# A change to a kernel

A Trainium2 kernel in raw Bass. Each change is traced through the code before it is run; then its result is given, and at the end why.

## The inputs

From the reference program:

~~~python
kernel_name = 'mk_adj_ffn_d1_adj_256_64fb1c'
~~~

The reference program's inputs, by name, type and shape:

~~~text
x: float32 [8, 2048, 256]
adj: int32 [8, 2048, 2048]
L0_gnn_W: float32 [512, 256]
L0_gnn_b: float32 [256]
L0_ffn_W_fx: float32 [512, 256]
L0_ffn_b_fx: float32 [512]
L0_ffn_W_x: float32 [512, 256]
L0_ffn_b_x: float32 [512]
L0_ffn_W_slice: float32 [64, 64]
L0_ffn_b_slice: float32 [64]
L0_ffn_temperature: float32 [1, 8, 1, 1]
L0_ffn_hy_in_w: float32 [1168, 512]
L0_ffn_hy_conv_w: float32 [640, 3]
L0_ffn_hy_conv_b: float32 [640]
L0_ffn_hy_dt_bias: float32 [8]
L0_ffn_hy_A_log: float32 [8]
L0_ffn_hy_D: float32 [8]
L0_ffn_hy_fcD_w: float32 [8, 512]
L0_ffn_hy_norm_w: float32 [512]
L0_ffn_hy_out_w: float32 [512, 512]
L0_ffn_out_w: float32 [256, 512]
L0_ffn_out_b: float32 [256]
~~~

## The kernel

This version passes the check below. Parts that the changes do not touch are left out, as marked.

~~~python
from contextlib import ExitStack
import concourse.bass as bass
from concourse import mybir
F32 = mybir.dt.float32
BF16 = mybir.dt.bfloat16
I32 = mybir.dt.int32
U32 = mybir.dt.uint32
ALU = mybir.AluOpType
ACT = mybir.ActivationFunctionType
AX_X = mybir.AxisListType.X
P = 128
B, N, C = 8, 2048, 256
H, HP, G = 8, 64, 64
DI = H * HP
NS = 64
CONV = DI + 2 * NS
K3 = 3
S = 25
TILES = N // P
PAIRS = TILES // 2
SEG = 8
NSEG = N // SEG
CAND = S + 1
TOP = 32
ROWS = N + 1
LN_EPS = 1e-5
BIG = 3.0e38
TOTAL = B * TILES
MIX_PAIRS = 5
LAG = TILES + 2 * MIX_PAIRS
CHUNK = 4
CATCH_UP = TOTAL - 6
PER_SLOT = 3
def adj_ffn(nc, x, adj, gnn_w, gnn_b, wfx_t, b_fx, w_x, b_x, wslice_t, b_slice, temperature,
# ... lines 35 to 38 left out
    tables = [nc.dram_tensor(f"normed_table{j}", (ROWS, C), F32, kind="Internal").ap() for j in range(2)]
    x2_rows = nc.dram_tensor("x2_rows", (B * N, C), F32, kind="Internal").ap()
    turned = nc.dram_tensor("turned_weights", (B * N, DI), F32, kind="Internal").ap()
    with ExitStack() as ctx:
        def sb(name, shape, dt=F32):
            return ctx.enter_context(nc.sbuf_tensor("sb_" + name, shape, dt))
        def sem(name):
            return ctx.enter_context(nc.semaphore(name))
        bank = [ctx.enter_context(nc.psum_tensor(f"bank{i}", [P, 512], F32)) for i in range(8)]
        ident = sb("ident", [P, P])
        ones = sb("ones", [P, P])
# ... lines 50 to 63 left out
        wg_b, bout = bias_rows[64:65, 0:C], bias_rows[64:65, C:2 * C]
# ... lines 65 to 80 left out
        w_out = sb("w_out", [P, 4, C])
# ... lines 82 to 97 left out
        h_t = sb("h_t", [P, 4, P])
# ... lines 99 to 146 left out
        ot_pair = sb("ot_pair", [P, 4, P])
        mix = sb("mix", [P, 4, C])
# ... lines 149 to 185 left out
        indices_ready = sem("indices_ready")
# ... lines 187 to 189 left out
        normed_ready = sem("normed_ready")
        h_psum = sem("h_psum")
        h_ready = sem("h_ready")
        gnn_psum = sem("gnn_psum")
        xn_free = sem("xn_free")
# ... lines 195 to 203 left out
        bits_psum = sem("bits_psum")
        keys_ready = sem("keys_ready")
        norm_used = sem("norm_used")
        exp_ready = sem("exp_ready")
# ... lines 208 to 210 left out
        final_psum = sem("final_psum")
        out_ready = sem("out_ready")
        sums_psum = sem("sums_psum")
        sums_copied = sem("sums_copied")
        slices_psum = sem("slices_psum")
        u_ready = sem("u_ready")
        ut_psum = sem("ut_psum")
        ut_ready = sem("ut_ready")
        v_psum = sem("v_psum")
        zdt_psum = sem("zdt_psum")
        z_used = sem("z_used")
        scanned = sem("scanned")
        xs_copied = sem("xs_copied")
        mix3_psum = sem("mix3_psum")
        mix_half = sem("mix_half")
        v3_ready = sem("v3_ready")
        softplus_parts = sem("softplus_parts")
        log_decay_ready = sem("log_decay_ready")
        decay_ready = sem("decay_ready")
        conv_psum = sem("conv_psum")
        conv_exp = sem("conv_exp")
        xbc_ready = sem("xbc_ready")
        spread_psum = sem("spread_psum")
        spread_copied = sem("spread_copied")
# ... lines 235 to 244 left out
        mix_psum = sem("mix_psum")
        mix_ready = sem("mix_ready")
        N_WEIGHTS = 20
        N_SLICE_LOADS = 7
        block = ctx.enter_context(nc.Block())
        def exists(m):
            return not isinstance(m, int) or 0 <= m < TOTAL
        def pairs(eng, b, start, pair, *flags):
            if start < PAIRS - 3:
                with eng.Fori(start, PAIRS - 2) as i:
                    pair(b, i, 1, *flags)
            else:
                pair(b, start, 1, *flags)
            pair(b, PAIRS - 2, 2, *flags)
            pair(b, PAIRS - 1, 0, *flags)
        def over_batches(eng, pair):
            pair(0, 0, 1, False, False)
            pairs(eng, 0, 1, pair, False, False)
            for i in range(MIX_PAIRS):
                pair(1, i, 1, False, True)
            pairs(eng, 1, MIX_PAIRS, pair, True, False)
            with eng.Fori(2, B - 1) as b:
                for i in range(MIX_PAIRS):
                    pair(b, i, 1, True, True)
                pairs(eng, b, MIX_PAIRS, pair, True, False)
            for i in range(PAIRS):
                pair(B - 1, i, 0, True, i < MIX_PAIRS)
# ... lines 272 to 285 left out
        def to_finish(n, p, s):
            if isinstance(n, int) and n >= CATCH_UP:
                start = CATCH_UP - LAG + PER_SLOT * (n - CATCH_UP)
                return [(m, m % 2, m // 2) for m in range(start, min(start + PER_SLOT, TOTAL - TILES))]
            return [(n - LAG, s, p - LAG // 2)]
        LAST_BANKS = (7, 5, 4, 3)
        def to_normalise(p, s, prepare):
            if prepare == 2:
                return [(slot, p + PAIRS + s) for slot in range(2)]
            return [(s, p + PAIRS)] if prepare else []
        @block.sync
        def _(sp):
# ... lines 298 to 306 left out
            def load_adjacency(m):
                sp.wait_ge(adj_used, m)
                sp.dma_start(adj_t[:, :], adj_rows[m * P:(m + 1) * P, :]).then_inc(adj_landed, 16)
# ... lines 310 to 345 left out
            ):
                sp.dma_start(dst, src).then_inc(weights_landed, 16)
            for m in range(3, 6):
                load_adjacency(m)
            sp.wait_ge(first_table_stored, 16 * TILES // CHUNK)
            def load_to_finish(m, s, loads):
                sp.wait_ge(final_psum, m + 1)
                sp.wait_ge(swt_stored[s], 16 * loads + 16)
                sp.dma_start(sw_cur[:, s, :], turned[bass.ds(m * P, P), :]).then_inc(swcur_landed[s], 16)
                sp.wait_ge(out_ready, m + 1)
                sp.wait_ge(x2_stored[s], 16 * loads + 16)
                sp.dma_start(x2_back[:, s, :], x2_rows[bass.ds(m * P, P), :]).then_inc(x2_landed[s], 16)
            def store_finished(m, s):
                sp.wait_ge(out_ready, m + 3)
                sp.dma_start(out_rows[bass.ds(m * P, P), :], out_t[:, s, :]).then_inc(out_stored[s], 16)
            def pair(b, i, prepare, finish, own):
                p = b * PAIRS + i
                for s in range(2):
# ... lines 364 to 376 left out
                    for slot, q in to_normalise(p, s, prepare):
                        sp.wait_ge(normed_ready, 2 * q + slot - 1)
                        sp.dma_start(ln_x[:, slot, :], x_rows[bass.ds((2 * q + slot) * P, P), :]
                                     ).then_inc(lnx_landed[slot], 16)
                    for slot, q in to_normalise(p, s, prepare):
                        row = (2 * i + s if prepare == 1 else 2 * (i + s) + slot) * P
                        sp.wait_ge(normed_ready, 2 * q + slot + 1)
                        sp.dma_start(tables[1 - own][bass.ds(row, P), :], ln_out[:, slot, :]
                                     ).then_inc(table_stored[slot], 16)
                    sp.wait_ge(x2_ready, n + 1)
                    sp.dma_start(x2_rows[bass.ds(n * P, P), :], x2[:, s, :]).then_inc(x2_stored[s], 16)
# ... lines 388 to 392 left out
            over_batches_by_table(sp, pair)
            sp.wait_ge(gather_free, TOTAL + 2)
            for s in range(2):
                sp.wait_ge(swt_stored[s], 16 * (TOTAL // 2 + 1))
                sp.wait_ge(x2_stored[s], 16 * (TOTAL // 2 + 1))
            for k in range(TILES // CHUNK):
                rows = slice((TOTAL - TILES + k * CHUNK) * P, (TOTAL - TILES + (k + 1) * CHUNK) * P)
# ... lines 400 to 402 left out
            for q in range(PAIRS):
                m = TOTAL - TILES + 2 * q
                sp.wait_ge(out_ready, m + 4)
                sp.dma_start(out_rows[m * P:(m + 2) * P, :].rearrange("(m p) c -> p m c", p=P),
                             last_x2[:, 2 * q:2 * q + 2, :]).then_inc(last_stored, 16)
            sp.wait_ge(last_stored, 16 * PAIRS)
            for s in range(2):
                sp.wait_ge(out_stored[s], 16 * ((TOTAL - TILES) // 2 + 1))
                sp.wait_ge(table_stored[s], 16 * (TOTAL // 2 + 1))
            sp.wait_ge(zero_rows_stored, 32)
        @block.gpsimd
        def _(pool):
            steps = [0]
            def stepped(ins):
                steps[0] += 1
                ins.then_inc(const_step, 1)
            def wait_steps():
                pool.wait_ge(const_step, steps[0])
# ... lines 421 to 438 left out
            def diagonal(view, base, pattern, fill=1.0):
                stepped(pool.affine_select(out=view, in_=view, compare_op=ALU.not_equal, fill=fill, base=base,
                                           pattern=pattern, channel_multiplier=1))
# ... lines 442 to 458 left out
            pool.wait_ge(first_table_stored, 16 * TILES // CHUNK)
            def pair(b, i, prepare, finish, own):
                p = b * PAIRS + i
                for s in range(2):
# ... lines 463 to 473 left out
            over_batches_by_table(pool, pair)
        @block.vector
        def _(v):
            def make_keys(m):
                v.wait_ge(bits_psum, m + 1)
                v.scalar_tensor_tensor(out=keys[:, :], in0=bank[7][:, C:2 * C], scalar=0.0, in1=seg_base[:, :],
                                       op0=ALU.is_gt, op1=ALU.mult)
                v.drain()
                v.tensor_tensor(keys[:, :], keys[:, :], bank[7][:, C:2 * C], ALU.add).then_inc(keys_ready, 1)
            def top32(*jobs):
                for r in range(TOP // 8):
                    v.drain()
                    for best, values, reach in jobs:
                        v.max(best[:, 8 * r:8 * r + 8], values[:, 0:reach[r]])
                    if r < TOP // 8 - 1:
                        v.drain()
                        for best, values, reach in jobs:
                            part = values[:, 0:reach[r]]
                            v.match_replace(part, best[:, 8 * r:8 * r + 8], part, 0.0)
            by_segment = (top_keys, keys[:, :], [NSEG] * (TOP // 8))
            by_column = (first, cand[:, :, :].rearrange("p s e -> p (s e)"),
                         [min(8 * (r + 1), CAND) * SEG for r in range(TOP // 8)])
            def unpack_segments():
                v.drain()
                v.tensor_copy(top_int[:, :], top_keys[:, :])
                v.drain()
                v.tensor_scalar(top_base[:, :], top_int[:, :], 5, 0xFFF8, ALU.logical_shift_right, ALU.bitwise_and)
                v.tensor_tensor(cand_bit[:, :, :], top_int[:, 0:CAND].unsqueeze(2).to_broadcast([P, CAND, SEG]),
                                bit_mask[:, :].unsqueeze(1).to_broadcast([P, CAND, SEG]), ALU.bitwise_and)
                v.drain()
                v.tensor_tensor(cand[:, :, :], top_base[:, 0:CAND].unsqueeze(2).to_broadcast([P, CAND, SEG]),
                                bit_index[:, :].unsqueeze(1).to_broadcast([P, CAND, SEG]), ALU.subtract)
                v.drain()
                v.scalar_tensor_tensor(out=cand[:, :, :].rearrange("p s e -> p (s e)"),
                                       in0=cand_bit[:, :, :].rearrange("p s e -> p (s e)"), scalar=0.0,
                                       in1=cand[:, :, :].rearrange("p s e -> p (s e)"),
                                       op0=ALU.is_gt, op1=ALU.mult)
            def table_indices(s):
                v.tensor_scalar(indices[:, s, 0:S], first[:, 0:S], -1.0, float(N), ALU.mult, ALU.add
                                ).then_inc(indices_ready, 1)
            def maximum_floor(s):
                v.tensor_scalar(floor[:, s:s + 1], first[:, S:S + 1], 0.0, -BIG, ALU.is_gt, ALU.mult)
# ... lines 516 to 525 left out
            v.sem_inc(swt_kept, 2)
            v.sem_inc(out_ready, 2)
            v.sem_inc(norm_used, 2)
            for s in range(2):
# ... lines 530 to 544 left out
            v.wait_ge(first_rstd_ready, 1)
            for m in range(TILES):
                last = v.tensor_scalar(first_x[:, m, :], first_x[:, m, :], first_mv[:, m, 0:1], first_rstd[:, m:m + 1],
                                       ALU.subtract, ALU.mult)
                if m % CHUNK == CHUNK - 1:
                    last.then_inc(first_normed, 1)
            v.wait_ge(consts_ready, 1)
            for m in range(4):
                make_keys(m)
                top32(by_segment)
                unpack_segments()
                if m < 3:
                    top32(by_column)
                if m < 2:
                    v.drain()
                    table_indices(m)
                    maximum_floor(m)
            v.wait_ge(slices_landed, 16 * N_SLICE_LOADS)
            v.tensor_scalar(rtemp[:, :], rtemp[:, :], 1e-6, None, ALU.max)
            v.drain()
            v.reciprocal(rtemp[:, :], rtemp[:, :])
            v.drain()
# ... lines 567 to 576 left out
            v.tensor_scalar(neg_a[:, :], neg_a[:, :], 88.0, None, ALU.min).then_inc(a_log_capped, 1)
            v.tensor_scalar(bout, bout, 1.0 / H, None, ALU.mult)
            for k in range(4):
                v.tensor_scalar(w_hyout[:, k, :], w_hyout[:, k, :], normw[:, k:k + 1], None, ALU.mult)
# ... lines 581 to 584 left out
            def finish_tile(m, s, q):
                v.wait_ge(x2_landed[s], 16 * (q + 1))
                v.wait_ge(out_stored[s], 16 * (q + 1))
                v.wait_ge(final_psum, m + 3)
                v.tensor_tensor(out_t[:, s, :], x2_back[:, s, :], bank[7][:, 0:C], ALU.add).then_inc(out_ready, 1)
            def head_maxima(m):
                v.wait_ge(logits_psum, m + 1)
                v.tensor_reduce(head_neg[:, :], bank[5][:, :].rearrange("p (h g) -> p h g", h=H), AX_X, ALU.max,
                                negate=True).then_inc(max_ready, 1)
            def slice_weights(m):
                v.wait_ge(exp_ready, m + 1)
                v.reciprocal(head_rec[:, :], head_sum[:, :])
                v.drain()
                v.tensor_tensor(sw[:, :].rearrange("p (h g) -> p h g", h=H),
                                expo[:, :].rearrange("p (h g) -> p h g", h=H),
                                head_rec[:, :].unsqueeze(2).to_broadcast([P, H, G]), ALU.mult
                                ).then_inc(sw_ready, 1)
            def add_norm(m, s):
                v.wait_ge(swt_kept, m + 3)
                v.tensor_tensor(norm_sum[:, :], norm_sum[:, :], norm_part[:, s, :], ALU.add).then_inc(norm_used, 1)
            def pair(b, i, prepare, finish, mixing):
                p = b * PAIRS + i
                for s in range(2):
                    n = 2 * p + s
                    v.wait_ge(rows_gathered[s], 16 * S * (p + 1))
                    if exists(n + 2):
                        table_indices(s)
                    v.tensor_reduce(agg[:, :], gathered[:, s, :].rearrange("p (k c) -> p c k", k=S), AX_X, ALU.max
                                    ).then_inc(gather_free, 1)
                    v.drain()
                    v.tensor_scalar(agg_f[:, :], agg[:, :], floor[:, s:s + 1], None, ALU.max).then_inc(agg_ready, 1)
                    ending = to_finish(n, p, s) if finish else []
                    for m, slot, q in ending:
                        finish_tile(m, slot, q)
                    if exists(n - 2):
                        add_norm(n - 2, s)
                    if mixing:
                        mix_steps(b, i, s, 0)
                    if exists(n - 1):
                        head_maxima(n - 1)
                    if exists(n + 4):
                        make_keys(n + 4)
                    if exists(n + 2):
                        maximum_floor(s)
                    if exists(n + 4):
                        top32(by_segment, by_column)
                    elif exists(n + 3):
                        top32(by_column)
                    if mixing:
                        mix_steps(b, i, s, 1)
                    if exists(n - 1):
                        slice_weights(n - 1)
                    v.wait_ge(x_landed[s], 16 * (p + 1))
                    v.wait_ge(x2_stored[s], 16 * (p + 1))
                    v.wait_ge(gnn_psum, n + 1)
                    v.scalar_tensor_tensor(out=x2[:, s, :], in0=bank[4][:, 0:C], scalar=0.0, in1=x_t[:, s, :],
                                           op0=ALU.max, op1=ALU.add).then_inc(x2_ready, 1)
                    v.drain()
                    v.bn_stats(stats2[:, :], x2[:, s, :]).then_inc(x_free, 1)
                    v.drain()
                    v.bn_aggr(mv2[:, :], stats2[:, :]).then_inc(ln2_var_ready, 1)
                    if exists(n + 4):
                        unpack_segments()
                    if mixing:
                        mix_steps(b, i, s, 2)
            def copy_sums(done):
                v.drain()
                v.tensor_copy(snorm[:, :], norm_sum[:, :])
                v.drain()
                v.memset(norm_sum[:, :], 0.0)
                v.wait_ge(sums_psum, done)
                v.tensor_copy(tok_sum[:, 1, :], bank[1][:, :]).then_inc(sums_copied, 1)
            def slice_tokens(done):
                by_head = "p (h c) -> p h c"
                v.wait_ge(slices_psum, done)
                v.tensor_scalar(den[:, :], bank[6][0:G, 0:H], 1e-5, None, ALU.add)
                v.tensor_tensor(u[:, :].rearrange(by_head, h=H), bfx[:, :].rearrange(by_head, h=H),
                                bank[6][0:G, 0:H].unsqueeze(2).to_broadcast([G, H, HP]), ALU.mult)
                v.drain()
                v.reciprocal(rden[:, :], den[:, :])
                v.tensor_tensor(u[:, :], u[:, :], bank[2][0:G, :], ALU.add)
                v.drain()
                v.tensor_tensor(u[:, :].rearrange(by_head, h=H), u[:, :].rearrange(by_head, h=H),
                                rden[:, :].unsqueeze(2).to_broadcast([G, H, HP]), ALU.mult).then_inc(u_ready, 1)
            def conv_taps(done):
                v.wait_ge(v_psum, done)
                taps = conv_bc[:, :].rearrange("p (c k) -> p k c", k=K3)
                for k in range(K3):
                    v.tensor_tensor(v3[:, k, 0:DI], bank[2][0:G, :], taps[:, k, 0:DI], ALU.mult)
                    last = v.tensor_tensor(v3[:, k, DI:CONV], bank[6][0:G, 0:2 * NS], taps[:, k, DI:CONV], ALU.mult)
                last.then_inc(v3_ready, 1)
# ... lines 676 to 689 left out
            def conv_silu(done):
                v.wait_ge(conv_exp, done)
                for part, conv in ((slice(DI, CONV), bank[6][:, 0:2 * NS]), (slice(0, DI), prod)):
                    v.tensor_scalar(xbc[:, part], xbc[:, part], 1.0, None, ALU.add)
                    v.drain()
                    v.reciprocal(xbc[:, part], xbc[:, part])
                    v.drain()
                    last = v.tensor_tensor(xbc[:, part], xbc[:, part], conv, ALU.mult)
                    if part.start == DI:
                        last.then_inc(xbc_ready, 1)
                v.drain()
            def scan_decays(done):
                v.wait_ge(spread_psum, done)
                v.tensor_tensor_scan(prod, bank[2][:, :], delta[:, :, :].rearrange("p h t -> p (h t)"),
                                     0.0, ALU.mult, ALU.add).then_inc(scanned, 1)
# ... lines 705 to 730 left out
            def divide_by_root(done):
                v.wait_ge(rs_ready, done)
                v.tensor_scalar(yg, yg, rs[:, 1:2], None, ALU.mult).then_inc(yg_ready, 1)
            def pair_outputs(done):
                v.wait_ge(ot_psum, done)
                ot = bank[2][:, 0:4 * G].rearrange("p (m g) -> p m g", m=4)
                v.tensor_copy(ot_pair[0:G, :, 0:G], ot[0:G])
                v.tensor_copy(ot_pair[G:P, :, G:P], ot[G:P]).then_inc(ot_ready, 1)
            def keep_mix(done):
                v.wait_ge(mix_psum, done)
                v.tensor_copy(mix[:, 2, :], bank[6][:, 0:C])
                v.wait_ge(mix3_psum, done)
                v.tensor_copy(mix[:, 3, :], bank[2][:, 0:C]).then_inc(mix_ready, 1)
            steps = {(1, 0): (copy_sums,), (1, 2): (slice_tokens,), (2, 2): (conv_taps,), (4, 0): (decays,),
                     (5, 0): (conv_silu,), (5, 2): (scan_decays,), (6, 1): (mixing_weights,), (7, 0): (gate,),
                     (7, 1): (divide_by_root,), (8, 1): (pair_outputs,), (9, 2): (keep_mix,)}
            def mix_steps(b, i, s, point):
                for step in steps.get((2 * i + s, point), ()):
                    step(b)
            over_batches(v, pair)
            head_maxima(TOTAL - 1)
            slice_weights(TOTAL - 1)
            add_norm(TOTAL - 2, 0)
            v.drain()
            add_norm(TOTAL - 1, 1)
            for at in sorted(steps):
                for step in steps[at]:
                    step(B)
            v.drain()
            for j in range(TILES):
                if j % CHUNK == 0:
                    v.wait_ge(last_landed[j // CHUNK], 32)
                v.wait_ge(final_psum, TOTAL - TILES + j + 3)
                v.tensor_tensor(last_x2[:, j, :], last_x2[:, j, :], bank[LAST_BANKS[j % 4]][:, 0:C], ALU.add
                                ).then_inc(out_ready, 1)
        @block.scalar
        def _(act):
            def normalise(dst, src, mv, part, ready):
                nc.scalar.activation(part[:, 0:1], mv[:, 1:2], ACT.Ln, bias=eps_col[:, 0:1])
                nc.scalar.activation(part[:, 2:3], mv[:, 0:1], ACT.Copy, scale=-1.0)
                act.drain()
                nc.scalar.activation(part[:, 1:2], part[:, 0:1], ACT.Exp, scale=-0.5)
                act.drain()
                nc.scalar.activation(part[:, 3:4], part[:, 2:3], ACT.Identity, scale=part[:, 1:2])
                act.drain()
                nc.scalar.activation(dst, src, ACT.Identity, scale=part[:, 1:2], bias=part[:, 3:4]
                                     ).then_inc(ready, 1)
            def normalise1(m, s, q):
                act.wait_ge(table_stored[s], 16 * (q + 1))
                act.wait_ge(lnx_landed[s], 16 * (q + 1))
                nc.scalar.activation(ln_out[:, s, :], ln_x[:, s, :], ACT.Copy, accum_out=moments1[:, 0:1])
                act.drain()
                nc.scalar.activation(moments1[:, 1:2], moments1[:, 0:1], ACT.Copy, scale=-1.0 / C)
                act.drain()
                nc.scalar.activation(ln_out[:, s, :], ln_x[:, s, :], ACT.Square, bias=moments1[:, 1:2],
                                     accum_out=moments1[:, 2:3])
                act.drain()
                nc.scalar.activation(rstd1[:, 0:1], moments1[:, 2:3], ACT.Ln, scale=1.0 / C, bias=eps_col[:, 0:1])
                act.drain()
                nc.scalar.activation(rstd1[:, 1:2], rstd1[:, 0:1], ACT.Exp, scale=-0.5)
                act.drain()
                nc.scalar.activation(rstd1[:, 3:4], moments1[:, 1:2], ACT.Identity, scale=rstd1[:, 1:2])
                act.drain()
                nc.scalar.activation(ln_out[:, s, :], ln_x[:, s, :], ACT.Identity, scale=rstd1[:, 1:2],
                                     bias=rstd1[:, 3:4]).then_inc(normed_ready, 1)
            def make_mask(m):
                act.wait_ge(adj_landed, 16 * (m + 1))
                if not isinstance(m, int) or m > 0:
                    act.wait_ge(bits_psum, m)
                nc.scalar.activation(mask[:, :, :], adj_t[:, :].rearrange("p (g e) -> p e g", e=SEG), ACT.Sign
                                     ).then_inc(adj_used, 1)
                act.drain()
                nc.scalar.activation(mask[:, :, :], mask[:, :, :], ACT.Square).then_inc(masked, 1)
            def exponentials(m):
                act.wait_ge(max_ready, m + 1)
                for h in range(H):
                    cols = slice(h * G, (h + 1) * G)
                    last = nc.scalar.activation(expo[:, cols], bank[5][:, cols], ACT.Exp, bias=head_neg[:, h:h + 1],
                                                accum_out=head_sum[:, h:h + 1])
                last.then_inc(exp_ready, 1)
            def keep_turned(m, s, q):
                act.wait_ge(swt_stored[s], 16 * (q + 1))
                act.wait_ge(norm_used, m + 1)
                act.wait_ge(swt_psum, m + 1)
                for k in range(4):
                    cols = slice(k * P, (k + 1) * P)
                    last = nc.scalar.activation(swt_out[:, s, cols], bank[3][:, cols], ACT.Copy,
                                                accum_out=norm_part[:, s, k:k + 1])
                last.then_inc(swt_kept, 1)
                act.wait_ge(swt_kept, m + 3)
                act.dma_start(turned[bass.ds(m * P, P), :], swt_out[:, s, :]).then_inc(swt_stored[s], 16)
# ... lines 822 to 826 left out
            nc.scalar.activation(first_rstd, first_rstd, ACT.Exp, scale=-0.5).then_inc(first_rstd_ready, 1)
            for m in range(5):
                make_mask(m)
            act.wait_ge(a_log_capped, 1)
            nc.scalar.activation(neg_a[:, :], neg_a[:, :], ACT.Exp).then_inc(neg_a_ready, 1)
            def pair(b, i, prepare, finish, mixing):
                p = b * PAIRS + i
                for s in range(2):
                    n = 2 * p + s
                    if mixing:
                        mix_steps(b, i, s, 0)
                    if exists(n - 1):
                        exponentials(n - 1)
                    act.wait_ge(h_psum, n + 1)
                    nc.scalar.activation(h_t[:, :, :], bank[3][:, :].rearrange("p (m c) -> p m c", m=4), ACT.Copy
                                         ).then_inc(h_ready, 1)
                    if exists(n + 5):
                        make_mask(n + 5)
                    for slot, q in to_normalise(p, s, prepare):
                        normalise1(2 * q + slot, slot, q)
                    if mixing:
                        mix_steps(b, i, s, 1)
                    if exists(n - 1):
                        keep_turned(n - 1, 1 - s, p - 1 + s)
                    act.wait_ge(ln2_var_ready, n + 1)
                    normalise(xn2[:, s, :], x2[:, s, :], mv2, rstd2, xn2_ready)
                    act.wait_ge(xn2t_psum, n + 1)
                    nc.scalar.activation(xn2_t[:, :, :], bank[4][:, C:2 * C].rearrange("p (m c) -> p m c", m=2),
                                         ACT.Copy).then_inc(xn2t_ready, 1)
                    if mixing:
                        mix_steps(b, i, s, 2)
            def copy_sums(done):
                act.wait_ge(sums_psum, done)
                nc.scalar.activation(tok_sum[:, 0, :], bank[0][:, :], ACT.Copy).then_inc(sums_copied, 1)
            def copy_u(done):
                act.wait_ge(ut_psum, done)
                nc.scalar.activation(u_t[:, :, :], bank[6][:, 0:4 * G].rearrange("p (m g) -> p m g", m=4), ACT.Copy
                                     ).then_inc(ut_ready, 1)
            def softplus(done):
# ... lines 866 to 871 left out
                nc.scalar.activation(z_e, bank[2][0:G, :], ACT.Exp, scale=-1.0)
                nc.scalar.activation(z_r, bank[2][0:G, :], ACT.Copy).then_inc(z_used, 1)
                act.drain()
                nc.scalar.activation(dt_a[:, :], dt_a[:, :], ACT.Exp, scale=-1.0)
# ... lines 876 to 878 left out
            def exp_decays(done):
                act.wait_ge(log_decay_ready, done)
                nc.scalar.activation(decay[:, :], log_decay[:, :], ACT.Exp).then_inc(decay_ready, 1)
            def conv_exps(done):
                act.wait_ge(conv_psum, done)
                nc.scalar.activation(xbc[:, 0:DI], bank[2][:, :], ACT.Exp, scale=-1.0)
                nc.scalar.activation(xbc[:, DI:CONV], bank[6][:, 0:2 * NS], ACT.Exp, scale=-1.0)
                nc.scalar.activation(prod, bank[2][:, :], ACT.Copy).then_inc(conv_exp, 1)
            def copy_bc(done):
                act.wait_ge(spread_psum, done)
                nc.scalar.activation(bc_t, bank[6][0:G, 0:2 * P], ACT.Copy).then_inc(spread_copied, 1)
            def copy_xs(done):
                act.wait_ge(gram_psum, done)
                nc.scalar.activation(xs_t[:, :, :], bank[2][:, 0:4 * G].rearrange("p (m g) -> p m g", m=4), ACT.Copy
                                     ).then_inc(xs_copied, 1)
            def root_mean_square(done):
                act.wait_ge(ss_ready, done)
                nc.scalar.activation(rs[:, 0:1], ss[:, :], ACT.Ln, scale=1.0 / DI, bias=eps_col[0:G, 0:1])
                act.drain()
                nc.scalar.activation(rs[:, 1:2], rs[:, 0:1], ACT.Exp, scale=-0.5).then_inc(rs_ready, 1)
            def copy_yg(done):
                act.wait_ge(ygt_psum, done)
                nc.scalar.activation(yg_t[:, :, :], bank[6][:, 0:4 * G].rearrange("p (m g) -> p m g", m=4), ACT.Copy
                                     ).then_inc(ygt_ready, 1)
            def keep_mix(done):
                act.wait_ge(mix_psum, done)
                nc.scalar.activation(mix[:, 0:2, :], bank[2][:, :].rearrange("p (m c) -> p m c", m=2), ACT.Copy
                                     ).then_inc(mix_half, 1)
            steps = {(1, 0): (copy_sums,), (2, 0): (copy_u,), (3, 2): (softplus,), (4, 2): (exp_decays, conv_exps),
                     (5, 2): (copy_bc,), (6, 1): (copy_xs,), (7, 0): (root_mean_square,), (7, 2): (copy_yg,),
                     (9, 2): (keep_mix,)}
            def mix_steps(b, i, s, point):
                for step in steps.get((2 * i + s, point), ()):
                    step(b)
            over_batches(act, pair)
            exponentials(TOTAL - 1)
            keep_turned(TOTAL - 1, 1, TOTAL // 2 - 1)
            for at in sorted(steps):
                if keep_mix in steps[at]:
                    act.wait_ge(final_psum, TOTAL - TILES + 2)
                for step in steps[at]:
                    step(B)
        @block.tensor
        def _(pe):
            mm = nc.tensor.matmul
            def open_sums():
                for k in range(2):
                    mm(bank[k][:, :], zeros[0:1, 0:P], zeros[0:1, 0:1].to_broadcast([1, DI]), start=True, stop=False,
                       skip_group_check=True)
            def turn(bank_cols, source, size=P):
                return mm(bank_cols, source, ident[0:size, 0:size], start=True, stop=True)
            def finish_tile(m, s, loads, mixes):
                pe.wait_ge(mix_ready, mixes)
                pe.wait_ge(swcur_landed[s], 16 * loads)
                for k in range(4):
                    last = mm(bank[7][:, 0:C], sw_cur[:, s, k * P:(k + 1) * P], mix[:, k, :],
                              start=(k == 0), stop=(k == 3))
                last.then_inc(final_psum, 1)
            def pack_bits(m):
                pe.wait_ge(masked, m + 1)
                if not isinstance(m, int) or m > 0:
                    pe.wait_ge(keys_ready, m)
                for e in range(SEG):
                    last = mm(bank[7][:, C:2 * C], pack[:, e, :], mask[:, e, :], start=(e == 0), stop=(e == SEG - 1))
                last.then_inc(bits_psum, 1)
            def add_slices(m, s):
                pe.wait_ge(sw_ready, m + 1)
                for k in range(4):
                    last = nc.tensor.transpose(bank[3][:, k * P:(k + 1) * P], sw[:, k * P:(k + 1) * P], ident[:, :])
                last.then_inc(swt_psum, 1)
                for k in range(2):
                    mm(bank[k][:, :], xn2[:, s, k * P:(k + 1) * P], sw[:, :], start=False, stop=False,
                       skip_group_check=True)
            pe.wait_ge(consts_ready, 1)
            pack_bits(0)
            pack_bits(1)
            pe.wait_ge(slices_landed, 16 * N_SLICE_LOADS)
            for k in range(2):
# ... lines 957 to 960 left out
            for m in range(4):
                mm(bank[5][0:1, m * P:(m + 1) * P], bx_col[:, m:m + 1], slice_pair[:, :], start=True, stop=False)
                last = mm(bank[5][0:1, m * P:(m + 1) * P], ones[0:1, 0:1], b_slice2[:, :], start=False, stop=True)
            last.then_inc(setup_psum, 1)
            for m in range(2, 5):
                pack_bits(m)
            pe.wait_ge(dve_consts, 1)
            open_sums()
# ... lines 969 to 972 left out
            def pair(b, i, prepare, finish, mixing):
                p = b * PAIRS + i
                for s in range(2):
# ... lines 976 to 981 left out
                    last.then_inc(xn_free, 1)
                    ending = to_finish(n, p, s) if finish else []
                    for m, slot, q in ending:
                        pe.wait_ge(keys_ready, n + 4 if exists(n + 4) else TOTAL)
                        pe.wait_ge(out_ready, m + 2)
                        finish_tile(m, slot, q + 1, b - 1 if mixing else b)
                    if mixing:
                        mix_steps(b, i, s, 0)
                    pe.wait_ge(agg_ready, n + 1)
                    for k in range(2):
                        last = nc.tensor.transpose(bank[3][:, (2 + k) * P:(3 + k) * P], agg_f[:, k * P:(k + 1) * P],
                                                   ident[:, :])
                    last.then_inc(h_psum, 1)
                    pe.wait_ge(h_ready, n + 1)
                    for k in range(4):
                        mm(bank[4][:, 0:C], h_t[:, k, :], wg[:, k, :], start=(k == 0), stop=False)
                    mm(bank[4][:, 0:C], ones[64:65, :], wg_b, start=False, stop=True).then_inc(gnn_psum, 1)
                    if finish:
                        pe.wait_ge(out_ready, ending[-1][0] + 3)
                    if exists(n + 5):
                        pack_bits(n + 5)
                    else:
                        pe.wait_ge(keys_ready, TOTAL)
                    if mixing:
                        mix_steps(b, i, s, 1)
                    if exists(n - 1):
                        add_slices(n - 1, 1 - s)
                    pe.wait_ge(xn2_ready, n + 1)
                    for k in range(2):
                        last = nc.tensor.transpose(bank[4][:, C + k * P:C + (k + 1) * P],
                                                   xn2[:, s, k * P:(k + 1) * P], ident[:, :])
                    last.then_inc(xn2t_psum, 1)
                    pe.wait_ge(xn2t_ready, n + 1)
                    for k in range(2):
                        mm(bank[5][:, :], xn2_t[:, k, :], wlog[:, k, :], start=(k == 0), stop=False)
                    mm(bank[5][:, :], ones[0:1, :], blog, start=False, stop=True).then_inc(logits_psum, 1)
                    if mixing:
                        mix_steps(b, i, s, 2)
            def close_sums(done):
                for k in range(2):
                    last = mm(bank[k][:, :], zeros[0:1, 0:P], zeros[0:1, 0:1].to_broadcast([1, DI]), start=False,
                              stop=True, skip_group_check=True)
                last.then_inc(sums_psum, 1)
            def slice_tokens(done):
                pe.wait_ge(sums_copied, 2 * done)
                if not isinstance(done, int) or done < B:
                    open_sums()
                for h in range(H):
                    cols = slice(h * HP, (h + 1) * HP)
                    for k in range(2):
                        mm(bank[2][0:G, cols], tok_sum[:, k, cols], wfx[:, k, cols], start=(k == 0), stop=(k == 1))
                for j in range(2):
                    last = mm(bank[6][0:G, 0:H].rearrange("p (m j) -> p j m", j=2)[:, j, :],
                              ident[:, j * G:(j + 1) * G], snorm[:, :], start=True, stop=True)
                last.then_inc(slices_psum, 1)
            def turn_tokens(done):
                pe.wait_ge(u_ready, done)
                for k in range(4):
                    last = turn(bank[6][:, k * G:(k + 1) * G], u[:, k * P:(k + 1) * P], G)
                last.then_inc(ut_psum, 1)
            def project_xbc(done):
                pe.wait_ge(ut_ready, done)
                for dst, c0, c1 in ((bank[2][0:G, :], DI, 2 * DI), (bank[6][0:G, 0:2 * NS], 2 * DI, DI + CONV)):
                    for k in range(4):
                        last = mm(dst, u_t[:, k, :], w_in[:, k, c0:c1], start=(k == 0), stop=(k == 3))
                last.then_inc(v_psum, 1)
            def project_gate(done):
                pe.wait_ge(v3_ready, done)
                for k in range(4):
                    mm(bank[6][0:G, P:P + G], w_dt[:, k, :], u_t[:, k, :], start=(k == 0), stop=(k == 3))
                for k in range(4):
                    last = mm(bank[2][0:G, :], u_t[:, k, :], w_in[:, k, 0:DI], start=(k == 0), stop=(k == 3))
                last.then_inc(zdt_psum, 1)
            def convolve(done):
                pe.wait_ge(z_used, done)
                for dst, c0, c1 in ((bank[2][:, :], 0, DI), (bank[6][:, 0:2 * NS], DI, CONV)):
                    for k in range(K3):
                        mm(dst, shift[:, k, :], v3[:, k, c0:c1], start=(k == 0), stop=False)
                    last = mm(dst, ones[32:33, :], convb[:, c0:c1], start=False, stop=True)
                last.then_inc(conv_psum, 1)
            def spread(done):
                pe.wait_ge(decay_ready, done)
                pe.wait_ge(xbc_ready, done)
                for h in range(H):
                    mm(bank[2][:, h * G:(h + 1) * G], head_sel[:, h, :], decay[:, :], start=True, stop=True)
                mm(bank[6][:, 256:256 + H], dt_blocks[:, :], head_of_row[:, :], start=True, stop=True)
                for j in range(2):
                    last = turn(bank[6][0:G, j * P:(j + 1) * P], xbc[:, DI + j * NS:DI + (j + 1) * NS])
                last.then_inc(spread_psum, 1)
            def correlate(done):
                pe.wait_ge(scanned, done)
                pe.wait_ge(spread_copied, done)
                for k in range(4):
                    turn(bank[2][:, k * G:(k + 1) * G], xbc[0:G, k * P:(k + 1) * P], G)
                mm(bank[6][:, 264:264 + P], bc_t[:, 0:P], bc_t[:, P:2 * P], start=True, stop=True
                   ).then_inc(gram_psum, 1)
            def outputs(done):
                pe.wait_ge(xs_copied, done)
                pe.wait_ge(wmix_ready, done)
                for k in range(4):
                    mm(bank[6][0:G, 400:400 + H], xs_t[:, k, :], fcd[:, k, :], start=(k == 0), stop=False)
                mm(bank[6][0:G, 400:400 + H], ones[0:1, 0:G], dskip[:, :], start=False, stop=True)
                for h in range(H):
                    last = mm(bank[2][0:G, h * HP:(h + 1) * HP], w_mix[:, h, :], xbc[:, h * HP:(h + 1) * HP],
                              start=True, stop=True)
                last.then_inc(y_psum, 1)
            def turn_outputs(done):
                pe.wait_ge(yg_ready, done)
                for k in range(4):
                    last = turn(bank[6][:, k * G:(k + 1) * G], yg[:, k * P:(k + 1) * P], G)
                last.then_inc(ygt_psum, 1)
            def project_out(done):
                pe.wait_ge(ygt_ready, done)
                for m in range(4):
                    for k in range(4):
                        last = mm(bank[2][:, m * G:(m + 1) * G], w_hyout[:, k, m * P:(m + 1) * P], yg_t[:, k, :],
                                  start=(k == 0), stop=(k == 3))
                last.then_inc(ot_psum, 1)
            def make_mix(done):
                pe.wait_ge(ot_ready, done)
                for m in range(3):
                    dst = bank[2][:, m * C:(m + 1) * C] if m < 2 else bank[6][:, 0:C]
                    mm(dst, ot_pair[:, m, :], w_out[:, m, :], start=True, stop=False)
                    last = mm(dst, ones[64:65, :], bout, start=False, stop=True)
                last.then_inc(mix_psum, 1)
            def end_mix(done):
                pe.wait_ge(mix_half, done)
                mm(bank[2][:, 0:C], ot_pair[:, 3, :], w_out[:, 3, :], start=True, stop=False)
                mm(bank[2][:, 0:C], ones[64:65, :], bout, start=False, stop=True).then_inc(mix3_psum, 1)
            steps = {(0, 2): (close_sums,), (1, 1): (slice_tokens,), (2, 0): (turn_tokens,), (2, 1): (project_xbc,),
                     (3, 0): (project_gate,), (4, 1): (convolve,), (5, 1): (spread,), (6, 0): (correlate,),
                     (6, 2): (outputs,), (7, 1): (turn_outputs,), (8, 0): (project_out,), (9, 0): (make_mix,),
                     (9, 2): (end_mix,)}
            def mix_steps(b, i, s, point):
                for step in steps.get((2 * i + s, point), ()):
                    step(b)
            over_batches(pe, pair)
            add_slices(TOTAL - 1, 1)
            for at in sorted(steps):
                for step in steps[at]:
                    step(B)
            pe.wait_ge(mix_ready, B)
            pe.wait_ge(swt_kept, TOTAL + 2)
            for j in range(TILES):
                if j % CHUNK == 0:
                    pe.wait_ge(last_landed[j // CHUNK], 32)
                pe.wait_ge(out_ready, max(TOTAL - TILES + j - 4 + 3, TOTAL - TILES + 2))
                for k in range(4):
                    last = mm(bank[LAST_BANKS[j % 4]][:, 0:C], last_sw[:, j, k * P:(k + 1) * P], mix[:, k, :],
                              start=(k == 0), stop=(k == 3))
                last.then_inc(final_psum, 1)
def kernel(x, adj, L0_gnn_W, L0_gnn_b, L0_ffn_W_fx, L0_ffn_b_fx, L0_ffn_W_x, L0_ffn_b_x, L0_ffn_W_slice,
# ... lines 1134 to 1150 left out
    }
    nc = bacc.Bacc("TRN2", target_bir_lowering=False, num_devices=1)
    inputs, args = {}, {}
    for name, array in arrays.items():
        inputs[f"in_{name}"] = np.ascontiguousarray(array)
        args[name] = nc.dram_tensor(f"in_{name}", array.shape, mybir.dt.from_np(array.dtype),
                                    kind="ExternalInput").ap()
    args["out"] = nc.dram_tensor("out_x", (B, N, C), F32, kind="ExternalOutput").ap()
# ... lines 1159 to 1162 left out
~~~

## The check

Each version is built for the chip and then run in the instruction-level simulator with its race detector on. The run must end, and the outputs must be finite and agree with the reference within bounds. A version can fail by a data race, a semaphore race, a deadlock, NaN or inf, wrong values, a read of memory that it has not written, or a refusal by the build. The simulator fills memory that was never written with NaN and refuses most reads of bytes that still belong to an earlier tile.

## Change 1, to the kernel above

~~~diff
--- before.py
+++ after.py
@@ -221,8 +221,6 @@
         z_used = sem("z_used")
         scanned = sem("scanned")
         xs_copied = sem("xs_copied")
-        mix3_psum = sem("mix3_psum")
-        mix_half = sem("mix_half")
         v3_ready = sem("v3_ready")
         softplus_parts = sem("softplus_parts")
         log_decay_ready = sem("log_decay_ready")
@@ -480,8 +478,8 @@
                                        op0=ALU.is_gt, op1=ALU.mult)
                 v.drain()
                 v.tensor_tensor(keys[:, :], keys[:, :], bank[7][:, C:2 * C], ALU.add).then_inc(keys_ready, 1)
-            def top32(*jobs):
-                for r in range(TOP // 8):
+            def top32(rounds, *jobs):
+                for r in rounds:
                     v.drain()
                     for best, values, reach in jobs:
                         v.max(best[:, 8 * r:8 * r + 8], values[:, 0:reach[r]])
@@ -490,6 +488,7 @@
                         for best, values, reach in jobs:
                             part = values[:, 0:reach[r]]
                             v.match_replace(part, best[:, 8 * r:8 * r + 8], part, 0.0)
+            HALVES = (range(0, TOP // 16), range(TOP // 16, TOP // 8))
             by_segment = (top_keys, keys[:, :], [NSEG] * (TOP // 8))
             by_column = (first, cand[:, :, :].rearrange("p s e -> p (s e)"),
                          [min(8 * (r + 1), CAND) * SEG for r in range(TOP // 8)])
@@ -551,10 +550,10 @@
             v.wait_ge(consts_ready, 1)
             for m in range(4):
                 make_keys(m)
-                top32(by_segment)
+                top32(range(TOP // 8), by_segment)
                 unpack_segments()
                 if m < 3:
-                    top32(by_column)
+                    top32(range(TOP // 8), by_column)
                 if m < 2:
                     v.drain()
                     table_indices(m)
@@ -627,11 +626,9 @@
                     if exists(n + 2):
                         maximum_floor(s)
                     if exists(n + 4):
-                        top32(by_segment, by_column)
+                        top32(HALVES[0], by_segment, by_column)
                     elif exists(n + 3):
-                        top32(by_column)
-                    if mixing:
-                        mix_steps(b, i, s, 1)
+                        top32(HALVES[0], by_column)
                     if exists(n - 1):
                         slice_weights(n - 1)
                     v.wait_ge(x_landed[s], 16 * (p + 1))
@@ -643,6 +640,12 @@
                     v.bn_stats(stats2[:, :], x2[:, s, :]).then_inc(x_free, 1)
                     v.drain()
                     v.bn_aggr(mv2[:, :], stats2[:, :]).then_inc(ln2_var_ready, 1)
+                    if exists(n + 4):
+                        top32(HALVES[1], by_segment, by_column)
+                    elif exists(n + 3):
+                        top32(HALVES[1], by_column)
+                    if mixing:
+                        mix_steps(b, i, s, 1)
                     if exists(n + 4):
                         unpack_segments()
                     if mixing:
@@ -738,9 +741,7 @@
                 v.tensor_copy(ot_pair[G:P, :, G:P], ot[G:P]).then_inc(ot_ready, 1)
             def keep_mix(done):
                 v.wait_ge(mix_psum, done)
-                v.tensor_copy(mix[:, 2, :], bank[6][:, 0:C])
-                v.wait_ge(mix3_psum, done)
-                v.tensor_copy(mix[:, 3, :], bank[2][:, 0:C]).then_inc(mix_ready, 1)
+                v.tensor_copy(mix[:, 2:4, :], bank[6][:, :].rearrange("p (m c) -> p m c", m=2)).then_inc(mix_ready, 1)
             steps = {(1, 0): (copy_sums,), (1, 2): (slice_tokens,), (2, 2): (conv_taps,), (4, 0): (decays,),
                      (5, 0): (conv_silu,), (5, 2): (scan_decays,), (6, 1): (mixing_weights,), (7, 0): (gate,),
                      (7, 1): (divide_by_root,), (8, 1): (pair_outputs,), (9, 2): (keep_mix,)}
@@ -833,26 +834,26 @@
                 p = b * PAIRS + i
                 for s in range(2):
                     n = 2 * p + s
+                    act.wait_ge(h_psum, n + 1)
+                    nc.scalar.activation(h_t[:, :, :], bank[3][:, :].rearrange("p (m c) -> p m c", m=4), ACT.Copy
+                                         ).then_inc(h_ready, 1)
                     if mixing:
                         mix_steps(b, i, s, 0)
                     if exists(n - 1):
                         exponentials(n - 1)
-                    act.wait_ge(h_psum, n + 1)
-                    nc.scalar.activation(h_t[:, :, :], bank[3][:, :].rearrange("p (m c) -> p m c", m=4), ACT.Copy
-                                         ).then_inc(h_ready, 1)
-                    if exists(n + 5):
-                        make_mask(n + 5)
-                    for slot, q in to_normalise(p, s, prepare):
-                        normalise1(2 * q + slot, slot, q)
                     if mixing:
                         mix_steps(b, i, s, 1)
-                    if exists(n - 1):
-                        keep_turned(n - 1, 1 - s, p - 1 + s)
                     act.wait_ge(ln2_var_ready, n + 1)
                     normalise(xn2[:, s, :], x2[:, s, :], mv2, rstd2, xn2_ready)
                     act.wait_ge(xn2t_psum, n + 1)
                     nc.scalar.activation(xn2_t[:, :, :], bank[4][:, C:2 * C].rearrange("p (m c) -> p m c", m=2),
                                          ACT.Copy).then_inc(xn2t_ready, 1)
+                    if exists(n - 1):
+                        keep_turned(n - 1, 1 - s, p - 1 + s)
+                    if exists(n + 5):
+                        make_mask(n + 5)
+                    for slot, q in to_normalise(p, s, prepare):
+                        normalise1(2 * q + slot, slot, q)
                     if mixing:
                         mix_steps(b, i, s, 2)
             def copy_sums(done):
@@ -903,7 +904,7 @@
             def keep_mix(done):
                 act.wait_ge(mix_psum, done)
                 nc.scalar.activation(mix[:, 0:2, :], bank[2][:, :].rearrange("p (m c) -> p m c", m=2), ACT.Copy
-                                     ).then_inc(mix_half, 1)
+                                     ).then_inc(mix_ready, 1)
             steps = {(1, 0): (copy_sums,), (2, 0): (copy_u,), (3, 2): (softplus,), (4, 2): (exp_decays, conv_exps),
                      (5, 2): (copy_bc,), (6, 1): (copy_xs,), (7, 0): (root_mean_square,), (7, 2): (copy_yg,),
                      (9, 2): (keep_mix,)}
@@ -928,7 +929,7 @@
             def turn(bank_cols, source, size=P):
                 return mm(bank_cols, source, ident[0:size, 0:size], start=True, stop=True)
             def finish_tile(m, s, loads, mixes):
-                pe.wait_ge(mix_ready, mixes)
+                pe.wait_ge(mix_ready, 2 * mixes)
                 pe.wait_ge(swcur_landed[s], 16 * loads)
                 for k in range(4):
                     last = mm(bank[7][:, 0:C], sw_cur[:, s, k * P:(k + 1) * P], mix[:, k, :],
@@ -996,12 +997,6 @@
                     for k in range(4):
                         mm(bank[4][:, 0:C], h_t[:, k, :], wg[:, k, :], start=(k == 0), stop=False)
                     mm(bank[4][:, 0:C], ones[64:65, :], wg_b, start=False, stop=True).then_inc(gnn_psum, 1)
-                    if finish:
-                        pe.wait_ge(out_ready, ending[-1][0] + 3)
-                    if exists(n + 5):
-                        pack_bits(n + 5)
-                    else:
-                        pe.wait_ge(keys_ready, TOTAL)
                     if mixing:
                         mix_steps(b, i, s, 1)
                     if exists(n - 1):
@@ -1015,6 +1010,12 @@
                     for k in range(2):
                         mm(bank[5][:, :], xn2_t[:, k, :], wlog[:, k, :], start=(k == 0), stop=False)
                     mm(bank[5][:, :], ones[0:1, :], blog, start=False, stop=True).then_inc(logits_psum, 1)
+                    if finish:
+                        pe.wait_ge(out_ready, ending[-1][0] + 3)
+                    if exists(n + 5):
+                        pack_bits(n + 5)
+                    else:
+                        pe.wait_ge(keys_ready, TOTAL)
                     if mixing:
                         mix_steps(b, i, s, 2)
             def close_sums(done):
@@ -1099,19 +1100,14 @@
                 last.then_inc(ot_psum, 1)
             def make_mix(done):
                 pe.wait_ge(ot_ready, done)
-                for m in range(3):
-                    dst = bank[2][:, m * C:(m + 1) * C] if m < 2 else bank[6][:, 0:C]
+                for m in range(4):
+                    dst = bank[2 if m < 2 else 6][:, m % 2 * C:(m % 2 + 1) * C]
                     mm(dst, ot_pair[:, m, :], w_out[:, m, :], start=True, stop=False)
                     last = mm(dst, ones[64:65, :], bout, start=False, stop=True)
                 last.then_inc(mix_psum, 1)
-            def end_mix(done):
-                pe.wait_ge(mix_half, done)
-                mm(bank[2][:, 0:C], ot_pair[:, 3, :], w_out[:, 3, :], start=True, stop=False)
-                mm(bank[2][:, 0:C], ones[64:65, :], bout, start=False, stop=True).then_inc(mix3_psum, 1)
             steps = {(0, 2): (close_sums,), (1, 1): (slice_tokens,), (2, 0): (turn_tokens,), (2, 1): (project_xbc,),
                      (3, 0): (project_gate,), (4, 1): (convolve,), (5, 1): (spread,), (6, 0): (correlate,),
-                     (6, 2): (outputs,), (7, 1): (turn_outputs,), (8, 0): (project_out,), (9, 0): (make_mix,),
-                     (9, 2): (end_mix,)}
+                     (6, 2): (outputs,), (7, 1): (turn_outputs,), (8, 0): (project_out,), (9, 0): (make_mix,)}
             def mix_steps(b, i, s, point):
                 for step in steps.get((2 * i + s, point), ()):
                     step(b)
@@ -1120,7 +1116,7 @@
             for at in sorted(steps):
                 for step in steps[at]:
                     step(B)
-            pe.wait_ge(mix_ready, B)
+            pe.wait_ge(mix_ready, 2 * B)
             pe.wait_ge(swt_kept, TOTAL + 2)
             for j in range(TILES):
                 if j % CHUNK == 0:
~~~

### Trace

1. The hunks, in order.
 - Semaphores `mix3_psum` and `mix_half` are removed.
 - `top32` takes `rounds`, and `HALVES` is (0,1) and (2,3).
 - The prologue calls pass `range(4)`.
 - DVE `pair`: rounds 0,1 stay in place. Rounds 2,3 and `mix_steps(...,1)` move behind `bn_aggr`.
 - DVE `keep_mix`: one copy of bank 6 (512 columns) into `mix[:, 2:4, :]`, incrementing `mix_ready`.
 - ACT `pair`: the `h_t` copy goes first. `keep_turned`, `make_mask` and `normalise1` go behind the `xn2_t` copy.
 - ACT `keep_mix` increments `mix_ready`.
 - PE `finish_tile` waits for `2 * mixes`.
 - PE `pack_bits(n + 5)` and its waits move behind the logits.
 - `make_mix` makes four products in banks 2 and 6, and `end_mix` goes. The tail waits for `2 * B`.

2. Removed names. The printed uses of `mix_half` are ACT `keep_mix` and PE `end_mix`; those of `mix3_psum` are `end_mix` and DVE `keep_mix`. All of them are changed or gone, so no printed wait is orphaned.

3. `top32` split. Rounds 0 and 1 each run drain, max, drain, match_replace. Round 1 replaces because 1 < 3. Round 2 begins with `v.drain()`, so it sees round 1's replacements, and round 3 only takes the max. `unpack_segments` opens with a drain before reading `top_keys`. Is `first` overwritten too early? In trip n, `table_indices(s)` and `maximum_floor(s)` read it for tile n+2 before round 0 of tile n+3. `cand` is refilled only by `unpack_segments`, still behind round 3. `keys` is rewritten in trip n+1. At n = 125, `exists(128)` holds for neither n+3 nor n+4, and both halves skip. At n = 124 both take the `elif`. The two halves agree.

4. `make_mix` banks. m = 0,1 give bank 2 columns 0:256 and 256:512; m = 2,3 give bank 6 likewise. Each is 256 fp32 inside one bank. The second `start=True` in bank 6 clears bits of a group already closed, and the Trainium skill's "PSUM — Partial Sum Buffer" says that bits, not data, are cleared. Does anyone still read bank 6? ACT `copy_yg` read it before `ygt_ready`, and `project_out` waited for that. The DVE steps before `pair_outputs` precede it in DVE order, and `ot_ready` follows. Bank 2's last reader is `pair_outputs` itself. The writes are ordered.

5. `keep_mix` reads. The view `bank[6]` as [128, 2, 256] matches `mix[:, 2:4, :]`. It is one PSUM input with fp32 output to SBUF, legal on DVE. ACT reads bank 2 at the same time, a different bank. PE's next write to banks 2 and 6 is `slice_tokens` at (1,1), behind `sums_copied >= 2*done`; both copiers come after their own `keep_mix`. This replaces the protection that `mix_half` gave.

6. `mix_ready` values. Batch 1: trip 9 issues `make_mix(1)`; ACT and DVE add one each, giving 2. Trip 10 (n = 26, m = 0) waits for 2*1. Batch 2, trips 0 to 9 wait for 2*(2-1) = 2, already reached; trip 10 waits for 4. Could ACT supply both increments? Its second needs `mix_psum` 2, which PE issues only after its waits for 2. The tail reaches 16 = 2*B. Overwriting `mix` needs `mix_psum`, from PE after the old batch's last `finish_tile` matmuls, and the skill page "TensorE: Matmul & The Clock Gate" gives matmul completion in program order.

7. Bank 7. PE `finish_tile` in trip n waits for `keys_ready` n+4, so the DVE reads of tile n+3's bits are over. DVE `finish_tile` waits for `final_psum`, then `make_keys(n+4)` waits for `bits_psum` n+5, now posted at the end of PE trip n-1. `pack_bits(n+5)` still has the waits for `out_ready` and `keys_ready` n+5. Only its place moved, so bank 7 remains serialised.

8. Does the mask chain hang? `make_mask(n+5)` waits for `bits_psum` n+5 (PE trip n-1). PE's pack in trip n waits for `masked` n+6. Before that, ACT needs `xn2t_psum` n+1 and `swt_psum` n, both issued by PE before the pack. No printed cycle. For n = 0, `bits_psum` 5 comes from the prologue.

9. ACT order. `h_psum` n+1 needs DVE's `agg_ready`, set before DVE's mix point 0, and PE's point 0. PE's point-0 waits (`u_ready`, `v3_ready`, `scanned`, `spread_copied`, `ygt_ready`, `ot_ready`) are all met by earlier trips. ACT's `copy_u` waits for `ut_psum`, issued in PE's point 0. No loop forms.

10. Point 1 on DVE now follows `gnn_psum` n+1. At trip 7, PE `turn_outputs` waits for `yg_ready`. DVE reaches `divide_by_root` after `exp_ready` (ACT, after `root_mean_square`, fed by the DVE gate at point 0) and after `gnn_psum`, which PE posts before its point 1. The chain ends. Trips 6 and 8 wait for `gram_psum` and `ot_psum`, from PE's point 0.

11. Banks 5 and 4, and `sw`. Logits n overwrite bank 5 after `sw_ready` n, which follows `exp_ready` n. The gnn product in bank 4 follows `xn2t_ready` of the previous trip. `mv2` in trip n is rewritten after `exp_ready` n, which ACT posts after `normalise` of n-1. `sw` is rewritten after logits n, issued behind `add_slices(n-1)`. All close.

12. Bank 3. `keep_turned(n-1)` now reads it after `xn2t_ready`, so PE's waits on `xn2_ready` no longer order that read before trip n+1's bank-3 transposes. What does? In trip n+1 `h_psum` is preceded by transposes into columns 256:512, and the first printed PE wait there is `agg_ready`, which DVE posts before `add_norm`. The PE lines at the trip's start are left out. The primed `v.sem_inc(swt_kept, 2)` with the m+3 readers has no printed need for its offset. A PE wait for n+1 in trip n would be met at n = 0 and 1 only by that priming, and would cover `keep_turned(n-2)`. This fits but stays unseen.

13. SP. `load_adjacency(n+6)` would need `adj_used` n+6, now late in ACT's trip n, behind `ln2_var_ready`. If SP issued tile n's `x_t` load behind it, DVE's `x_landed` would hang. The SP lines holding those loads are left out. The printed parts are harmless: the table store waits for `normed_ready` of the same trip, and ACT needs nothing from SP behind it. DVE needs the x2 store two trips later.

14. `norm_part`: `keep_turned(n-1)` waits for `norm_used` n, posted by `add_norm(n-3)` in DVE trip n-1. `add_norm(n-2)` waits for `swt_kept` n+1, from ACT trip n-1. Both look back, so the later position adds no cycle.

15. Weighing. Every printed chain closes. The riskiest new access is the late bank-3 read in `keep_turned`, closed only if the unseen head of the PE trip waits for `swt_kept`, as the priming by 2 suggests. Among printed accesses it is the bank-6 second half, closed by `pe.wait_ge(ot_ready, done)` and `sums_copied`. Residual risks are a bank-3 race and an SP ordering hang. The forecast is a pass.

Verdict before the run: it passes the check (chance of passing: 77 in 100).

### Result

The version failed with a data race.

~~~text
RaceCondition: Single-core race (core 0)
READ(sb_first) without proper synchronization with prior op WRITE(sb_first) which is DVE instruction #4534, but this READ is only synchronized with DVE instructions through #4533.
Prior Instruction I-9493 : DVE Max out=[dt.float32@sb_first_set+24:[[32, 128], [1, 8]]] in=[dt.float32@sb_cand_set:[[208, 128], [1, 208]]] 
Current Instruction I-9495 : DVE TensorScalarPtr wait:S[rows_gathered1]>=25200 out=[dt.uint32@sb_indices_set+32:[[64, 128], [1, 25]]] in=[dt.float32@sb_first_set:[[32, 128], [1, 25]], -1, 2048] op0=AluOpType.mult reverse0=False op1=AluOpType.add reverse1=False apply_transpose=False is_tensor_scalar_addr=False is_scalar_tensor_tensor=False is_tensor_tensor_scan=False negate_second_output=False  update:S[indices_ready]++1
~~~

## Trying a fix

The current instruction waits for `rows_gathered1` at 25200 = 16 * 25 * 63, so it is `table_indices(1)` in trip n = 125. It reads `first[:, 0:25]`. The prior `v.max` wrote eight elements of `first` from all 208 columns of `cand`: round 3 of `by_column`. In trip 124 `exists(128)` fails, so the `elif` runs `top32(HALVES[1], by_column)` and `unpack_segments`, with its opening drain, is skipped. Moving rounds 2 and 3 behind `bn_aggr` put them after the drains of `slice_weights` and the normalisation, which had separated this write from the read. Element 24 can therefore be stale. A drain is needed between them. Only this branch lacks one, since earlier trips drain in `unpack_segments`, so it belongs there rather than in `table_indices`.

~~~diff
--- before.py
+++ after.py
@@ -645,4 +645,5 @@
                     elif exists(n + 3):
                         top32(HALVES[1], by_column)
+                        v.drain()
                     if mixing:
                         mix_steps(b, i, s, 1)
~~~

The drain orders round 3's `v.max` before both the `table_indices(1)` and the `maximum_floor(1)` of trip 125. It changes no count and waits on no other engine. Trips 126 and 127 read no new indices. What the run has not shown is the end: the last trips and the final mix, where `mix_ready` must reach 16 and both copiers follow the last `finish_tile`. Their printed chains close; an unseen bank-3 or store ordering remains the main risk. Chance of passing: 90 in 100.

The patched version passed the check.

The pass confirms that one `v.drain()` in the `elif` branch, reached only in trip 124, cures the reported race, and that the last trips and the final mix also end with right values. The split of `top32` and every moved block stay. The printed lines show no other place to mend. The patched version was not run on a chip.

## Why change 1 failed

A dependent read on the same engine needs a drain, or a wait from which the producer's completion follows, between it and the write. The Trainium skill's page "VectorE: DVE Perf Modes" says that the pipeline flush after an op does not make such a read safe, and reports stale tails between consecutive ops. The wait on `rows_gathered` is no intervening datapath op, so a chip is exposed too where that wait is already met when the last Max is issued. Before the change, the drain in `slice_weights` and those after the `x2` sum stood between round 3 and the next trip. The `rows_gathered` wait orders gathers, not the last Max.

The trace in hindsight. Step 3 went wrong. It found the very trip, "At n = 124 both take the `elif`", and closed with "The two halves agree". It asked only whether `first` was overwritten too early, never whether the last Max had finished before the next read. The drain it relied on, "`unpack_segments` opens with a drain", is guarded by `if exists(n + 4):`. Listing what follows the moved `elif` in that trip would have shown the gap.

Step 10 also claimed too much: it said trip 6 waits for `gram_psum` and called the gate the feed of `root_mean_square`, but the bodies of `mixing_weights` and `gate` are left out.

Step 12 overlooked a printed order, so step 15's "closed only if" is false for most trips. Up to n = 122, PE's `pack_bits(n + 5)` waits for `masked` n+6 at the end of trip n. ACT posts that after `keep_turned(n - 1)` has read bank 3 and waited for its own `swt_kept`, so the read is over before trip n+1's transposes. Only the later trips rest on the lines left out. In finishing trips `agg_ready` is not the first printed PE wait either, since the `keys_ready` wait comes before it. Step 15's ranking named bank 3 and the SP order and missed the fault; the patched version passed with both as the change left them.

To carry over. When Vector work moves to the end of a loop trip, take the last trips, where guarded blocks drop out, and check that a drain or a wait that covers the producer still stands between its last write and the next trip's first read.
